# A change to a kernel

A Trainium2 kernel in raw Bass. Each change is traced through the code before it is run; then its result is given, and at the end why.

## The inputs

From the reference program:

~~~python
kernel_name = 'mk_dlrm_tower_d1_rec_r8_a422c8'
~~~

The reference program's inputs, by name, type and shape:

~~~text
r_dense_x: float32 [512, 128]
ids: int32 [512, 26]
tbl_0: float32 [125000, 128]
tbl_1: float32 [12500, 128]
tbl_2: float32 [12500, 128]
tbl_3: float32 [1250, 128]
tbl_4: float32 [1250, 128]
tbl_5: float32 [1000, 128]
tbl_6: float32 [1000, 128]
tbl_7: float32 [12500, 128]
tbl_8: float32 [12500, 128]
tbl_9: float32 [12500, 128]
tbl_10: float32 [12500, 128]
tbl_11: float32 [1000, 128]
tbl_12: float32 [1000, 128]
tbl_13: float32 [12500, 128]
tbl_14: float32 [1250, 128]
tbl_15: float32 [1250, 128]
tbl_16: float32 [1000, 128]
tbl_17: float32 [1000, 128]
tbl_18: float32 [1000, 128]
tbl_19: float32 [1000, 128]
tbl_20: float32 [1250, 128]
tbl_21: float32 [12500, 128]
tbl_22: float32 [1250, 128]
tbl_23: float32 [1250, 128]
tbl_24: float32 [1250, 128]
tbl_25: float32 [1250, 128]
W_top1: float32 [479, 512]
b_top1: float32 [512]
W_top2: float32 [512, 256]
b_top2: float32 [256]
W_top3: float32 [256, 1]
~~~

## The kernel

This version passes the check below.

~~~python
import numpy as np
import concourse.bass as bass
from concourse import mybir
from contextlib import ExitStack
B = 512
D = 128
F = 26
NF = F + 1
PAIRS = NF * (NF - 1) // 2
H1, H2 = 512, 256
P = 128
QP = 32
QUADS = P // QP
PICKED = [5, 6, 11, 12]
GATHERED = [f for f in range(F) if f not in PICKED]
VECTORS = GATHERED + [F] + PICKED
PICKED_ROWS = 1000
PICK_K = 8
PICK_P = PICKED_ROWS // PICK_K
TILE_B = 128
TURNS = B // TILE_B
UNIT_B = 64
UNITS = TILE_B // UNIT_B
FPG = P // UNIT_B
GATHERS = len(GATHERED) // FPG
SLOTS = UNITS * GATHERS
GPT = 4
TPT = -(-GATHERS // GPT)
TILES = UNITS * TPT
ET_BANKS = 2
HALF = len(PICKED) // 2
CLASS_B = UNIT_B // QUADS
GW = 28
JB = GW // QUADS
N1 = H1 // P
N2 = H2 // P
LAST = TURNS - 1
def interaction_kernel(nc, x, ids, base, picked_ids, picked_row, picked_tables, table, w1z, w1x, b1, w2, b2, w3, out):
    fp32 = mybir.dt.float32
    bf16 = mybir.dt.bfloat16
    fp16 = mybir.dt.float16
    i32 = mybir.dt.int32
    ALU = mybir.AluOpType
    ACT = mybir.ActivationFunctionType
    ctx = ExitStack()
    with ctx:
        def sb(name, shape, dt=fp32):
            return ctx.enter_context(nc.sbuf_tensor(name, shape, dt))
        def pb(name, shape):
            return ctx.enter_context(nc.psum_tensor(name, shape, fp32))
        def sem(name):
            return ctx.enter_context(nc.semaphore(name))
        ids_sb = sb("ids_sb", [P, TURNS * SLOTS], i32)
        base_sb = sb("base_sb", [P, GATHERS], i32)
        idx_all = sb("idx_all", [P, (TURNS + 1) * SLOTS], i32)
        idx_now = sb("idx_now", [P, UNITS, GATHERS], i32)
        rows = sb("rows", [P, SLOTS, D])
        pid_i = sb("pid_i", [PICK_P, TURNS, len(PICKED) * TILE_B], i32)
        pid = sb("pid", [PICK_P, TURNS + 1, len(PICKED) * TILE_B], fp16)
        prow = sb("prow", [PICK_P, PICK_K])
        tab = [sb(f"tab{k}", [PICK_P, PICK_K, D]) for k in range(len(PICKED))]
        res = [sb(f"res{k}", [PICK_P, PICK_K, D]) for k in range(len(PICKED))]
        low = [sb(f"low{k}", [PICK_P, PICK_K, D], bf16) for k in range(len(PICKED))]
        onehot = [sb(f"onehot{k}", [PICK_P, PICK_K, TILE_B], bf16) for k in range(len(PICKED))]
        picked = sb("picked", [P, len(PICKED), TILE_B])
        x_rows = sb("x_rows", [P, B // P, D])
        xt = sb("xt", [P, B])
        ident = sb("ident", [P, P])
        ct = sb("ct", [P, UNITS, UNIT_B, QP])
        z = sb("z", [P, JB, TILE_B])
        w1z_sb = sb("w1z_sb", [P, JB, H1])
        w1x_sb = sb("w1x_sb", [D, H1])
        w2_sb = sb("w2_sb", [P, N1, H2])
        w3_sb = sb("w3_sb", [P, N2])
        b1_sb = sb("b1_sb", [P, N1])
        b2_sb = sb("b2_sb", [P, N2])
        h1 = sb("h1", [P, N1, TILE_B])
        h2 = sb("h2", [P, N2, TILE_B])
        y_sb = sb("y_sb", [1, B])
        p_et = [pb(f"p_et{k}", [P, 512]) for k in range(ET_BANKS)]
        p_gram = [pb(f"p_gram{u}", [P, CLASS_B, GW]) for u in range(UNITS)]
        p_pick = pb("p_pick", [P, len(PICKED), TILE_B])
        p_mlp = [pb(f"p_mlp{k}", [P, 4, TILE_B]) for k in range(3)]
        p_h1 = [p_mlp[n * 2 // N1][:, n % (N1 // 2), :] for n in range(N1)]
        p_h2 = [p_mlp[2][:, 0, :], p_mlp[0][:, 2, :]]
        p_y = p_mlp[2][0:1, 1, :]
        s_ids = sem("s_ids")
        s_prow = sem("s_prow")
        s_pid = [sem(f"s_pid{t}") for t in range(TURNS)]
        s_tab = [sem(f"s_tab{k}") for k in range(len(PICKED))]
        s_x = sem("s_x")
        s_w = sem("s_w")
        s_idx_all = sem("s_idx_all")
        s_idx = [sem(f"s_idx{u}") for u in range(UNITS)]
        s_units = sem("s_units")
        s_row = [sem(f"s_row{g}") for g in range(SLOTS)]
        s_ident = sem("s_ident")
        s_zero = sem("s_zero")
        s_pid16 = sem("s_pid16")
        s_res = [sem(f"s_res{k}") for k in range(len(PICKED))]
        s_low = [sem(f"s_low{k}") for k in range(len(PICKED))]
        s_xp = sem("s_xp")
        s_xt = sem("s_xt")
        s_onehot = [sem(f"s_onehot{k}") for k in range(len(PICKED))]
        s_picked = [sem(f"s_picked{k}") for k in range(len(PICKED))]
        s_stage = [sem(f"s_stage{h}") for h in range(2)]
        s_et = [sem(f"s_et{t}") for t in range(TILES)]
        s_ct = [sem(f"s_ct{t}") for t in range(TILES)]
        s_cx = [sem(f"s_cx{u}") for u in range(UNITS)]
        s_gram = [sem(f"s_gram{u}") for u in range(UNITS)]
        s_z_dve = [sem(f"s_z_dve{u}") for u in range(UNITS)]
        s_z_act = [sem(f"s_z_act{u}") for u in range(UNITS)]
        s_h1p = [sem(f"s_h1p{k}") for k in range(2)]
        s_h1_dve = sem("s_h1_dve")
        s_h1_act = sem("s_h1_act")
        s_h2p = sem("s_h2p")
        s_h2_dve = sem("s_h2_dve")
        s_h2_act = sem("s_h2_act")
        s_yp = sem("s_yp")
        s_y = sem("s_y")
        s_out = sem("s_out")
        block = ctx.enter_context(nc.Block())
        def done(i):
            return i + 2
        def gathers_of(t):
            return range(t * GPT, min((t + 1) * GPT, GATHERS))
        def samples_of(m):
            if isinstance(m, int) and m >= LAST:
                return slice((m - LAST) * UNIT_B, (m - LAST + 1) * UNIT_B)
            return slice(0, TILE_B)
        def top_half(t):
            return t[:].bitcast(bf16).rearrange("p k (d h) -> p k d h", h=2)[:, :, :, 1]
        def one_turn(t, i):
            return t[:, i, :] if isinstance(i, int) else t[:, bass.ds(i, 1), :].rearrange("p a n -> p (a n)")
        def copy_tiles(engine, copy, mine, i, u):
            engine.wait_ge(s_gram[u], done(i - 1))
            for t in range(TPT):
                tile = u * TPT + t
                if tile % 2 != mine:
                    continue
                engine.wait_ge(s_et[tile], done(i))
                f0, n = t * GPT * FPG, FPG * len(gathers_of(t))
                src = p_et[tile % ET_BANKS][:, 0:n * UNIT_B].rearrange("p (f s) -> p s f", s=UNIT_B)
                copy(ct[:, u, :, f0:f0 + n], src).then_inc(s_ct[tile], 1)
        def copy_z(engine, copy, i, u, classes, finished):
            engine.wait_ge(s_gram[u], done(i))
            engine.wait_ge(s_h1p[0], done(i - 1))
            for s in classes:
                for j in range(QUADS):
                    b0 = u * UNIT_B + s * CLASS_B
                    last = copy(z[QP * j:QP * (j + 1), :, b0:b0 + CLASS_B],
                                p_gram[u][QP * s:QP * (s + 1), :, JB * j:JB * (j + 1)].rearrange("p b g -> p g b"))
            last.then_inc(finished[u], 1)
        @block.sync
        def _(sp):
            sp.dma_start(ids_sb[:], ids).then_inc(s_ids, 16)
            for k in range(len(PICKED)):
                sp.dma_start(tab[k][:], picked_tables[k]).then_inc(s_tab[k], 16)
                if k == 0:
                    sp.dma_start(x_rows[:], x).then_inc(s_x, 16)
            for t in range(1, TURNS):
                sp.dma_start(pid_i[:, t, :], picked_ids[t:t + 1, :].broadcast_to([PICK_P, len(PICKED) * TILE_B]))\
                    .then_inc(s_pid[t], 16)
            sp.dma_start(w1x_sb[:], w1x).then_inc(s_w, 16)
            sp.dma_start(w1z_sb[:], w1z).then_inc(s_w, 16)
            sp.dma_start(w2_sb[:], w2).then_inc(s_w, 16)
            sp.dma_start(w3_sb[:], w3).then_inc(s_w, 16)
            sp.dma_start(b1_sb[:], b1).then_inc(s_w, 16)
            sp.dma_start(b2_sb[:], b2).then_inc(s_w, 16)
            sp.wait_ge(s_y, done(LAST + 1))
            sp.dma_start(out, y_sb[:]).then_inc(s_out, 16)
            sp.wait_ge(s_out, 16)
        @block.gpsimd
        def _(pool):
            nc.gpsimd.memset(ident[:], 0.0).then_inc(s_ident, 1)
            pool.wait_ge(s_ident, 1)
            nc.gpsimd.affine_select(out=ident[:], in_=ident[:], compare_op=ALU.not_equal, fill=1.0, base=0,
                                    pattern=[[-1, P]], channel_multiplier=1).then_inc(s_ident, 1)
            with pool.Fori(0, TURNS) as i:
                for u in range(UNITS):
                    pool.wait_ge(s_idx[u], i + 1)
                    pool.sem_inc(s_units, 1)
                    for g in range(GATHERS):
                        slot = u * GATHERS + g
                        pool.indirect_dma_start(
                            out=rows[:, slot, :], out_offset=None, in_=table,
                            in_offset=bass.IndirectOffsetOnAxis(ap=idx_now[:, u, g:g + 1], axis=0),
                        ).then_inc(s_row[slot], 16)
        @block.vector
        def _(dve):
            nc.vector.memset(idx_all[:, TURNS * SLOTS:], 0).then_inc(s_idx_all, 1)
            dve.wait_ge(s_ids, 32)
            nc.vector.tensor_tensor(
                idx_all[:, 0:TURNS * SLOTS].rearrange("p (v g) -> p v g", g=GATHERS),
                ids_sb[:].rearrange("p (v g) -> p v g", g=GATHERS),
                base_sb[:].rearrange("p (a g) -> p a g", a=1).broadcast_to([P, TURNS * UNITS, GATHERS]),
                ALU.add).then_inc(s_idx_all, 1)
            dve.wait_ge(s_idx_all, 2)
            for u in range(UNITS):
                nc.vector.tensor_copy(idx_now[:, u, :], idx_all[:, u * GATHERS:(u + 1) * GATHERS]).then_inc(s_idx[u], 1)
            nc.vector.memset(ct[:, :, :, NF:QP], 0.0).then_inc(s_zero, 1)
            nc.vector.memset(pid[:, TURNS, :], 0.0).then_inc(s_zero, 1)
            for s in [*s_ct[0::2], *s_z_dve, s_y, s_h1_dve, s_h2_dve]:
                dve.sem_inc(s, 1)
            def one_hot(i, tables):
                for k in tables:
                    now = slice(k * TILE_B, (k + 1) * TILE_B)
                    for c in range(PICK_K):
                        last = nc.vector.tensor_scalar(onehot[k][:, c, :], one_turn(pid, i)[:, now], prow[:, c:c + 1],
                                                       None, ALU.is_equal)
                    last.then_inc(s_onehot[k], 1)
            dve.wait_ge(s_prow, 16)
            dve.wait_ge(s_pid16, 1)
            for k in range(len(PICKED)):
                one_hot(0, [k])
                dve.wait_ge(s_tab[k], 16)
                nc.vector.tensor_tensor(res[k][:], tab[k][:], top_half(tab[k]), ALU.subtract).then_inc(s_res[k], 1)
                dve.wait_ge(s_res[k], 1)
                nc.vector.tensor_tensor(low[k][:], res[k][:], top_half(res[k]), ALU.subtract).then_inc(s_low[k], 1)
            def relu_h1(m):
                c = samples_of(m)
                dve.wait_ge(s_h2p, done(m - 1))
                dve.wait_ge(s_h1p[0], done(m))
                for n in range(N1 // 2):
                    last = nc.vector.tensor_scalar(h1[:, n, c], p_h1[n][:, c], b1_sb[:, n:n + 1], 0.0, ALU.add, ALU.max)
                last.then_inc(s_h1_dve, 1)
            def relu_h2(m):
                c = samples_of(m)
                dve.wait_ge(s_yp, done(m - 1))
                dve.wait_ge(s_h2p, done(m))
                nc.vector.tensor_scalar(h2[:, 0, c], p_h2[0][:, c], b2_sb[:, 0:1], 0.0, ALU.add,
                                        ALU.max).then_inc(s_h2_dve, 1)
            def copy_y(m, at):
                dve.wait_ge(s_yp, done(m))
                nc.vector.tensor_copy(y_sb[0:1, at], p_y[:, samples_of(m)]).then_inc(s_y, 1)
            def tiles(i, u, more=True):
                copy_tiles(dve, nc.vector.tensor_copy, 0, i, u)
                if more:
                    for t in range(TPT):
                        dve.wait_ge(s_et[u * TPT + t], done(i))
                    nc.vector.tensor_copy(idx_now[:, u, :], idx_all[:, bass.ds((i + 1) * SLOTS + u * GATHERS, GATHERS)])\
                        .then_inc(s_idx[u], 1)
            def products(i, u):
                copy_z(dve, nc.vector.tensor_copy, i, u, range(0, QUADS, 2), s_z_dve)
            def next_one_hot(i, tables):
                for k in tables:
                    dve.wait_ge(s_picked[k], i)
                    one_hot(i, [k])
            dve.wait_ge(s_zero, 2)
            tiles(0, 0)
            dve.wait_ge(s_pid16, TURNS)
            next_one_hot(1, range(len(PICKED)))
            dve.wait_ge(s_w, 16 * 6)
            with dve.Fori(0, LAST) as i:
                products(i, 0)
                tiles(i, 1)
                products(i, 1)
                next_one_hot(i + 2, range(HALF))
                relu_h1(i)
                next_one_hot(i + 2, range(HALF, len(PICKED)))
                relu_h2(i)
                tiles(i + 1, 0)
                copy_y(i, bass.ds(i * TILE_B, TILE_B))
            products(LAST, 0)
            relu_h1(LAST)
            relu_h2(LAST)
            copy_y(LAST, slice(LAST * TILE_B, LAST * TILE_B + UNIT_B))
            tiles(LAST, 1, more=False)
            products(LAST, 1)
            relu_h1(LAST + 1)
            relu_h2(LAST + 1)
            copy_y(LAST + 1, slice(LAST * TILE_B + UNIT_B, TURNS * TILE_B))
        @block.scalar
        def _(act):
            act.dma_start(base_sb[:], base).then_inc(s_ids, 16)
            act.dma_start(pid_i[:, 0, :], picked_ids[0:1, :].broadcast_to([PICK_P, len(PICKED) * TILE_B]))\
                .then_inc(s_pid[0], 16)
            act.dma_start(prow[:], picked_row).then_inc(s_prow, 16)
            for s in [*s_ct[1::2], *s_cx, *s_z_act, s_h1_act, s_h2_act]:
                act.sem_inc(s, 1)
            def narrow_ids(i):
                act.wait_ge(s_pid[i], 16)
                nc.scalar.copy(pid[:, i, :], pid_i[:, i, :]).then_inc(s_pid16, 1)
            def stage(i, h):
                ks = slice(h * HALF, (h + 1) * HALF)
                for k in range(h * HALF, (h + 1) * HALF):
                    act.wait_ge(s_picked[k], i + 1)
                for u in range(UNITS):
                    act.wait_ge(s_cx[u], done(i - 1))
                nc.scalar.copy(picked[:, ks, :], p_pick[:, ks, :]).then_inc(s_stage[h], 1)
            def columns(i, u):
                act.wait_ge(s_gram[u], done(i - 1))
                for h in range(2):
                    act.wait_ge(s_stage[h], i + 1)
                nc.scalar.copy(ct[:, u, :, len(GATHERED)], xt[:, bass.ds(i * TILE_B + u * UNIT_B, UNIT_B)])
                nc.scalar.copy(ct[:, u, :, len(GATHERED) + 1:NF],
                               picked[:, :, u * UNIT_B:(u + 1) * UNIT_B].rearrange("p v s -> p s v"))\
                    .then_inc(s_cx[u], 1)
            def relu_h1(m):
                c = samples_of(m)
                act.wait_ge(s_h2p, done(m - 1))
                act.wait_ge(s_h1p[1], done(m))
                for n in range(N1 // 2, N1):
                    last = nc.scalar.activation(h1[:, n, c], p_h1[n][:, c], ACT.Relu, bias=b1_sb[:, n:n + 1])
                last.then_inc(s_h1_act, 1)
            def relu_h2(m):
                c = samples_of(m)
                act.wait_ge(s_yp, done(m - 1))
                act.wait_ge(s_h2p, done(m))
                nc.scalar.activation(h2[:, 1, c], p_h2[1][:, c], ACT.Relu, bias=b2_sb[:, 1:2]).then_inc(s_h2_act, 1)
            def tiles(i, u):
                copy_tiles(act, nc.scalar.copy, 1, i, u)
            def products(i, u):
                copy_z(act, nc.scalar.copy, i, u, range(1, QUADS, 2), s_z_act)
            narrow_ids(0)
            act.wait_ge(s_xp, 1)
            nc.scalar.copy(xt[:], p_mlp[2][:].rearrange("p n b -> p (n b)")).then_inc(s_xt, 1)
            act.wait_ge(s_zero, 2)
            act.wait_ge(s_xt, 1)
            stage(0, 0)
            stage(0, 1)
            for t in range(1, TURNS):
                narrow_ids(t)
            for u in range(UNITS):
                columns(0, u)
            tiles(0, 0)
            act.wait_ge(s_w, 16 * 6)
            with act.Fori(0, LAST) as i:
                products(i, 0)
                stage(i + 1, 0)
                tiles(i, 1)
                products(i, 1)
                stage(i + 1, 1)
                for u in range(UNITS):
                    columns(i + 1, u)
                relu_h1(i)
                relu_h2(i)
                tiles(i + 1, 0)
            products(LAST, 0)
            relu_h1(LAST)
            relu_h2(LAST)
            tiles(LAST, 1)
            products(LAST, 1)
            relu_h1(LAST + 1)
            relu_h2(LAST + 1)
        @block.tensor
        def _(pe):
            for s in [*s_et, *s_gram, *s_h1p, s_h2p, s_yp]:
                pe.sem_inc(s, 1)
            def pick(i, tables):
                for k in tables:
                    if k >= HALF:
                        pe.wait_ge(s_stage[0], i + 1)
                    elif not isinstance(i, int):
                        pe.wait_ge(s_stage[1], i)
                    pe.wait_ge(s_onehot[k], i + 1)
                    for n, part in enumerate((top_half(tab[k]), top_half(res[k]), low[k])):
                        if isinstance(i, int):
                            pe.wait_ge((s_tab[k], s_res[k], s_low[k])[n], (16, 1, 1)[n])
                        for c in range(PICK_K):
                            last = nc.tensor.matmul(p_pick[:, k, :], part[:, c, :], onehot[k][:, c, :],
                                                    start=(n == 0 and c == 0), stop=(n == 2 and c == PICK_K - 1))
                    last.then_inc(s_picked[k], 1)
            def transposes(i, u):
                for t in range(TPT):
                    tile = u * TPT + t
                    before = (tile - ET_BANKS) % TILES
                    pe.wait_ge(s_ct[before], done(i) if before < tile else done(i - 1))
                    for k, g in enumerate(gathers_of(t)):
                        slot = u * GATHERS + g
                        pe.wait_ge(s_row[slot], 16 * (i + 1))
                        last = nc.tensor.transpose(p_et[tile % ET_BANKS][:, k * P:(k + 1) * P], rows[:, slot, :],
                                                   ident[:])
                    last.then_inc(s_et[tile], 1)
            def products(i, u):
                for t in range(TPT):
                    pe.wait_ge(s_ct[u * TPT + t], done(i))
                pe.wait_ge(s_cx[u], done(i))
                pe.wait_ge(s_z_dve[u], done(i - 1))
                pe.wait_ge(s_z_act[u], done(i - 1))
                for b in range(CLASS_B):
                    for s in range(QUADS):
                        v = ct[:, u, s * CLASS_B + b, :]
                        last = nc.tensor.matmul(p_gram[u][QP * s:QP * (s + 1), b, :], v, v[:, 0:GW],
                                                start=True, stop=True)
                last.then_inc(s_gram[u], 1)
            def layer1(m, units, x_at):
                c = samples_of(m)
                turn = LAST if isinstance(m, int) else m
                pe.wait_ge(s_h1_act, done(m - 1))
                for n in [*range(N1 // 2, N1), *range(N1 // 2)]:
                    if n == 0:
                        pe.wait_ge(s_h1_dve, done(m - 1))
                        pe.wait_ge(s_h2_act, done(m - 1))
                    nc.tensor.matmul(p_h1[n][:, c], w1x_sb[:, n * P:(n + 1) * P], xt[:, x_at],
                                     start=True, stop=False)
                    if n == N1 // 2:
                        for u in units:
                            pe.wait_ge(s_z_dve[u], done(turn))
                            pe.wait_ge(s_z_act[u], done(turn))
                    for g in range(JB):
                        last = nc.tensor.matmul(p_h1[n][:, c], w1z_sb[:, g, n * P:(n + 1) * P], z[:, g, c],
                                                start=False, stop=(g == JB - 1))
                    if n == N1 - 1:
                        last.then_inc(s_h1p[1], 1)
                last.then_inc(s_h1p[0], 1)
            def layer2(m):
                c = samples_of(m)
                pe.wait_ge(s_y, done(m - 1))
                pe.wait_ge(s_h1_dve, done(m))
                pe.wait_ge(s_h1_act, done(m))
                for n in range(N2):
                    for k in range(N1):
                        last = nc.tensor.matmul(p_h2[n][:, c], w2_sb[:, k, n * P:(n + 1) * P], h1[:, k, c],
                                                start=(k == 0), stop=(k == N1 - 1))
                last.then_inc(s_h2p, 1)
            def layer3(m):
                c = samples_of(m)
                pe.wait_ge(s_h2_dve, done(m))
                pe.wait_ge(s_h2_act, done(m))
                for k in range(N2):
                    last = nc.tensor.matmul(p_y[:, c], w3_sb[:, k:k + 1], h2[:, k, c],
                                            start=(k == 0), stop=(k == N2 - 1))
                last.then_inc(s_yp, 1)
            pe.wait_ge(s_ident, 2)
            pe.wait_ge(s_x, 16)
            for t in range(B // P):
                last = nc.tensor.transpose(p_mlp[2][:, t, :], x_rows[:, t, :], ident[:])
            last.then_inc(s_xp, 1)
            pick(0, range(len(PICKED)))
            transposes(0, 0)
            pe.wait_ge(s_xt, 1)
            pe.wait_ge(s_w, 16 * 6)
            with pe.Fori(0, LAST) as i:
                products(i, 0)
                pick(i + 1, range(HALF))
                transposes(i, 1)
                products(i, 1)
                pick(i + 1, range(HALF, len(PICKED)))
                layer1(i, range(UNITS), bass.ds(i * TILE_B, TILE_B))
                layer2(i)
                transposes(i + 1, 0)
                layer3(i)
            x_at = LAST * TILE_B
            products(LAST, 0)
            layer1(LAST, [0], slice(x_at, x_at + UNIT_B))
            layer2(LAST)
            layer3(LAST)
            transposes(LAST, 1)
            products(LAST, 1)
            layer1(LAST + 1, [1], slice(x_at + UNIT_B, x_at + TILE_B))
            layer2(LAST + 1)
            layer3(LAST + 1)
def kernel(**inputs):
    import concourse.bacc as bacc
    from concourse.bass_utils import run_bass_kernel_spmd
    a = {k: np.asarray(v) for k, v in inputs.items()}
    tables = [a[f"tbl_{f}"] for f in GATHERED]
    starts = np.cumsum([0] + [t.shape[0] for t in tables[:-1]])
    ids = a["ids"][:, GATHERED].reshape(B // UNIT_B, UNIT_B, GATHERS, FPG).transpose(3, 1, 0, 2)
    base = np.repeat(starts.reshape(GATHERS, FPG).T, UNIT_B, axis=0).astype(np.int32)
    low, high = np.triu_indices(NF, k=1)
    pair = np.full((NF, NF), PAIRS)
    pair[low, high] = pair[high, low] = np.arange(PAIRS)
    rows = np.full((QUADS, QP, JB), PAIRS)
    for f in range(NF):
        for g in range(f + 1, NF):
            rows[g // JB, f, g % JB] = pair[VECTORS[f], VECTORS[g]]
    w1 = a["W_top1"]
    padded = np.concatenate([w1[:PAIRS], np.zeros((1, H1), w1.dtype)])
    arrays = {
        "x": a["r_dense_x"].reshape(B // P, P, D).transpose(1, 0, 2),
        "ids": ids.reshape(P, TURNS * SLOTS),
        "base": base,
        "picked_ids": a["ids"][:, PICKED].reshape(TURNS, TILE_B, len(PICKED)).transpose(0, 2, 1).reshape(TURNS, -1),
        "picked_row": np.arange(PICKED_ROWS, dtype=np.float32).reshape(PICK_P, PICK_K),
        "picked_tables": np.stack([a[f"tbl_{f}"].reshape(PICK_P, PICK_K, D) for f in PICKED]),
        "table": np.concatenate(tables),
        "w1z": padded[rows.reshape(P, JB)],
        "w1x": w1[PAIRS:],
        "b1": a["b_top1"].reshape(N1, P).T,
        "w2": a["W_top2"].reshape(N1, P, H2).transpose(1, 0, 2),
        "b2": a["b_top2"].reshape(N2, P).T,
        "w3": a["W_top3"].reshape(N2, P).T,
    }
    arrays = {k: np.ascontiguousarray(v) for k, v in arrays.items()}
    nc = bacc.Bacc("TRN2", target_bir_lowering=False, num_devices=1)
    args = [nc.dram_tensor(k, v.shape, mybir.dt.from_np(v.dtype), kind="ExternalInput").ap() for k, v in arrays.items()]
    out = nc.dram_tensor("y", (1, B), mybir.dt.float32, kind="ExternalOutput").ap()
    interaction_kernel(nc, *args, out)
    r = run_bass_kernel_spmd(nc, [arrays], core_ids=[0])
    return r.results[0]["y"].reshape(B, 1)
~~~

## The check

Each version is built for the chip and then run in the instruction-level simulator with its race detector on. The run must end, and the outputs must be finite and agree with the reference within bounds. A version can fail by a data race, a semaphore race, a deadlock, NaN or inf, wrong values, a read of memory that it has not written, or a refusal by the build. The simulator fills memory that was never written with NaN and refuses most reads of bytes that still belong to an earlier tile.

## Change 1, to the kernel above

~~~diff
--- before.py
+++ after.py
@@ -35,6 +35,7 @@
 N1 = H1 // P
 N2 = H2 // P
 LAST = TURNS - 1
+ZEROED = 5
 def interaction_kernel(nc, x, ids, base, picked_ids, picked_row, picked_tables, table, w1z, w1x, b1, w2, b2, w3, out):
     fp32 = mybir.dt.float32
     bf16 = mybir.dt.bfloat16
@@ -64,7 +65,7 @@
         onehot = [sb(f"onehot{k}", [PICK_P, PICK_K, TILE_B], bf16) for k in range(len(PICKED))]
         picked = sb("picked", [P, len(PICKED), TILE_B])
         x_rows = sb("x_rows", [P, B // P, D])
-        xt = sb("xt", [P, B])
+        xt = sb("xt", [P, TILE_B + B])
         ident = sb("ident", [P, P])
         ct = sb("ct", [P, UNITS, UNIT_B, QP])
         z = sb("z", [P, JB, TILE_B])
@@ -76,7 +77,7 @@
         b2_sb = sb("b2_sb", [P, N2])
         h1 = sb("h1", [P, N1, TILE_B])
         h2 = sb("h2", [P, N2, TILE_B])
-        y_sb = sb("y_sb", [1, B])
+        y_sb = sb("y_sb", [1, TILE_B + B])
         p_et = [pb(f"p_et{k}", [P, 512]) for k in range(ET_BANKS)]
         p_gram = [pb(f"p_gram{u}", [P, CLASS_B, GW]) for u in range(UNITS)]
         p_pick = pb("p_pick", [P, len(PICKED), TILE_B])
@@ -96,6 +97,7 @@
         s_row = [sem(f"s_row{g}") for g in range(SLOTS)]
         s_ident = sem("s_ident")
         s_zero = sem("s_zero")
+        s_pid16_0 = sem("s_pid16_0")
         s_pid16 = sem("s_pid16")
         s_res = [sem(f"s_res{k}") for k in range(len(PICKED))]
         s_low = [sem(f"s_low{k}") for k in range(len(PICKED))]
@@ -124,10 +126,10 @@
             return i + 2
         def gathers_of(t):
             return range(t * GPT, min((t + 1) * GPT, GATHERS))
-        def samples_of(m):
-            if isinstance(m, int) and m >= LAST:
-                return slice((m - LAST) * UNIT_B, (m - LAST + 1) * UNIT_B)
-            return slice(0, TILE_B)
+        def mlp_done(i):
+            return i + 3
+        def samples(i):
+            return bass.ds((i + 1) * TILE_B, TILE_B)
         def top_half(t):
             return t[:].bitcast(bf16).rearrange("p k (d h) -> p k d h", h=2)[:, :, :, 1]
         def one_turn(t, i):
@@ -144,7 +146,7 @@
                 copy(ct[:, u, :, f0:f0 + n], src).then_inc(s_ct[tile], 1)
         def copy_z(engine, copy, i, u, classes, finished):
             engine.wait_ge(s_gram[u], done(i))
-            engine.wait_ge(s_h1p[0], done(i - 1))
+            engine.wait_ge(s_h1p[0], mlp_done(i - 1))
             for s in classes:
                 for j in range(QUADS):
                     b0 = u * UNIT_B + s * CLASS_B
@@ -167,8 +169,8 @@
             sp.dma_start(w3_sb[:], w3).then_inc(s_w, 16)
             sp.dma_start(b1_sb[:], b1).then_inc(s_w, 16)
             sp.dma_start(b2_sb[:], b2).then_inc(s_w, 16)
-            sp.wait_ge(s_y, done(LAST + 1))
-            sp.dma_start(out, y_sb[:]).then_inc(s_out, 16)
+            sp.wait_ge(s_y, mlp_done(LAST))
+            sp.dma_start(out, y_sb[:, TILE_B:]).then_inc(s_out, 16)
             sp.wait_ge(s_out, 16)
         @block.gpsimd
         def _(pool):
@@ -200,6 +202,9 @@
                 nc.vector.tensor_copy(idx_now[:, u, :], idx_all[:, u * GATHERS:(u + 1) * GATHERS]).then_inc(s_idx[u], 1)
             nc.vector.memset(ct[:, :, :, NF:QP], 0.0).then_inc(s_zero, 1)
             nc.vector.memset(pid[:, TURNS, :], 0.0).then_inc(s_zero, 1)
+            nc.vector.memset(z[:], 0.0).then_inc(s_zero, 1)
+            nc.vector.memset(h1[:], 0.0).then_inc(s_zero, 1)
+            nc.vector.memset(xt[:, 0:TILE_B], 0.0).then_inc(s_zero, 1)
             for s in [*s_ct[0::2], *s_z_dve, s_y, s_h1_dve, s_h2_dve]:
                 dve.sem_inc(s, 1)
             def one_hot(i, tables):
@@ -209,30 +214,30 @@
                         last = nc.vector.tensor_scalar(onehot[k][:, c, :], one_turn(pid, i)[:, now], prow[:, c:c + 1],
                                                        None, ALU.is_equal)
                     last.then_inc(s_onehot[k], 1)
+            dve.wait_ge(s_pid[0], 16)
+            nc.vector.tensor_copy(pid[:, 0, :], pid_i[:, 0, :]).then_inc(s_pid16_0, 1)
             dve.wait_ge(s_prow, 16)
-            dve.wait_ge(s_pid16, 1)
+            dve.wait_ge(s_pid16_0, 1)
             for k in range(len(PICKED)):
                 one_hot(0, [k])
                 dve.wait_ge(s_tab[k], 16)
                 nc.vector.tensor_tensor(res[k][:], tab[k][:], top_half(tab[k]), ALU.subtract).then_inc(s_res[k], 1)
                 dve.wait_ge(s_res[k], 1)
                 nc.vector.tensor_tensor(low[k][:], res[k][:], top_half(res[k]), ALU.subtract).then_inc(s_low[k], 1)
-            def relu_h1(m):
-                c = samples_of(m)
-                dve.wait_ge(s_h2p, done(m - 1))
-                dve.wait_ge(s_h1p[0], done(m))
+            def relu_h1(i):
+                dve.wait_ge(s_h2p, mlp_done(i - 1))
+                dve.wait_ge(s_h1p[0], mlp_done(i))
                 for n in range(N1 // 2):
-                    last = nc.vector.tensor_scalar(h1[:, n, c], p_h1[n][:, c], b1_sb[:, n:n + 1], 0.0, ALU.add, ALU.max)
+                    last = nc.vector.tensor_scalar(h1[:, n, :], p_h1[n], b1_sb[:, n:n + 1], 0.0, ALU.add, ALU.max)
                 last.then_inc(s_h1_dve, 1)
-            def relu_h2(m):
-                c = samples_of(m)
-                dve.wait_ge(s_yp, done(m - 1))
-                dve.wait_ge(s_h2p, done(m))
-                nc.vector.tensor_scalar(h2[:, 0, c], p_h2[0][:, c], b2_sb[:, 0:1], 0.0, ALU.add,
-                                        ALU.max).then_inc(s_h2_dve, 1)
-            def copy_y(m, at):
-                dve.wait_ge(s_yp, done(m))
-                nc.vector.tensor_copy(y_sb[0:1, at], p_y[:, samples_of(m)]).then_inc(s_y, 1)
+            def relu_h2(i):
+                dve.wait_ge(s_yp, mlp_done(i - 1))
+                dve.wait_ge(s_h2p, mlp_done(i))
+                nc.vector.tensor_scalar(h2[:, 0, :], p_h2[0], b2_sb[:, 0:1], 0.0, ALU.add, ALU.max)\
+                    .then_inc(s_h2_dve, 1)
+            def copy_y(i):
+                dve.wait_ge(s_yp, mlp_done(i))
+                nc.vector.tensor_copy(y_sb[0:1, samples(i)], p_y).then_inc(s_y, 1)
             def tiles(i, u, more=True):
                 copy_tiles(dve, nc.vector.tensor_copy, 0, i, u)
                 if more:
@@ -246,37 +251,36 @@
                 for k in tables:
                     dve.wait_ge(s_picked[k], i)
                     one_hot(i, [k])
-            dve.wait_ge(s_zero, 2)
+            dve.wait_ge(s_zero, ZEROED)
             tiles(0, 0)
-            dve.wait_ge(s_pid16, TURNS)
+            dve.wait_ge(s_pid16, TURNS - 1)
             next_one_hot(1, range(len(PICKED)))
             dve.wait_ge(s_w, 16 * 6)
             with dve.Fori(0, LAST) as i:
+                relu_h1(i - 1)
+                relu_h2(i - 1)
                 products(i, 0)
+                copy_y(i - 1)
                 tiles(i, 1)
                 products(i, 1)
-                next_one_hot(i + 2, range(HALF))
-                relu_h1(i)
-                next_one_hot(i + 2, range(HALF, len(PICKED)))
-                relu_h2(i)
+                next_one_hot(i + 2, range(len(PICKED)))
                 tiles(i + 1, 0)
-                copy_y(i, bass.ds(i * TILE_B, TILE_B))
+            relu_h1(LAST - 1)
+            relu_h2(LAST - 1)
             products(LAST, 0)
+            copy_y(LAST - 1)
+            tiles(LAST, 1, more=False)
+            products(LAST, 1)
             relu_h1(LAST)
             relu_h2(LAST)
-            copy_y(LAST, slice(LAST * TILE_B, LAST * TILE_B + UNIT_B))
-            tiles(LAST, 1, more=False)
-            products(LAST, 1)
-            relu_h1(LAST + 1)
-            relu_h2(LAST + 1)
-            copy_y(LAST + 1, slice(LAST * TILE_B + UNIT_B, TURNS * TILE_B))
+            copy_y(LAST)
         @block.scalar
         def _(act):
             act.dma_start(base_sb[:], base).then_inc(s_ids, 16)
             act.dma_start(pid_i[:, 0, :], picked_ids[0:1, :].broadcast_to([PICK_P, len(PICKED) * TILE_B]))\
                 .then_inc(s_pid[0], 16)
             act.dma_start(prow[:], picked_row).then_inc(s_prow, 16)
-            for s in [*s_ct[1::2], *s_cx, *s_z_act, s_h1_act, s_h2_act]:
+            for s in [*s_ct[1::2], *s_cx, *s_z_act, s_h1_act, s_h1_act, s_h2_act]:
                 act.sem_inc(s, 1)
             def narrow_ids(i):
                 act.wait_ge(s_pid[i], 16)
@@ -292,60 +296,56 @@
                 act.wait_ge(s_gram[u], done(i - 1))
                 for h in range(2):
                     act.wait_ge(s_stage[h], i + 1)
-                nc.scalar.copy(ct[:, u, :, len(GATHERED)], xt[:, bass.ds(i * TILE_B + u * UNIT_B, UNIT_B)])
+                nc.scalar.copy(ct[:, u, :, len(GATHERED)], xt[:, bass.ds((i + 1) * TILE_B + u * UNIT_B, UNIT_B)])
                 nc.scalar.copy(ct[:, u, :, len(GATHERED) + 1:NF],
                                picked[:, :, u * UNIT_B:(u + 1) * UNIT_B].rearrange("p v s -> p s v"))\
                     .then_inc(s_cx[u], 1)
-            def relu_h1(m):
-                c = samples_of(m)
-                act.wait_ge(s_h2p, done(m - 1))
-                act.wait_ge(s_h1p[1], done(m))
+            def relu_h1(i):
+                act.wait_ge(s_h2p, mlp_done(i - 1))
+                act.wait_ge(s_h1p[1], mlp_done(i))
                 for n in range(N1 // 2, N1):
-                    last = nc.scalar.activation(h1[:, n, c], p_h1[n][:, c], ACT.Relu, bias=b1_sb[:, n:n + 1])
+                    last = nc.scalar.activation(h1[:, n, :], p_h1[n], ACT.Relu, bias=b1_sb[:, n:n + 1])
                 last.then_inc(s_h1_act, 1)
-            def relu_h2(m):
-                c = samples_of(m)
-                act.wait_ge(s_yp, done(m - 1))
-                act.wait_ge(s_h2p, done(m))
-                nc.scalar.activation(h2[:, 1, c], p_h2[1][:, c], ACT.Relu, bias=b2_sb[:, 1:2]).then_inc(s_h2_act, 1)
+            def relu_h2(i):
+                act.wait_ge(s_yp, mlp_done(i - 1))
+                act.wait_ge(s_h2p, mlp_done(i))
+                nc.scalar.activation(h2[:, 1, :], p_h2[1], ACT.Relu, bias=b2_sb[:, 1:2]).then_inc(s_h2_act, 1)
             def tiles(i, u):
                 copy_tiles(act, nc.scalar.copy, 1, i, u)
             def products(i, u):
                 copy_z(act, nc.scalar.copy, i, u, range(1, QUADS, 2), s_z_act)
-            narrow_ids(0)
             act.wait_ge(s_xp, 1)
-            nc.scalar.copy(xt[:], p_mlp[2][:].rearrange("p n b -> p (n b)")).then_inc(s_xt, 1)
-            act.wait_ge(s_zero, 2)
+            nc.scalar.copy(xt[:, TILE_B:], p_mlp[2][:].rearrange("p n b -> p (n b)")).then_inc(s_xt, 1)
+            for t in range(1, TURNS):
+                narrow_ids(t)
+            act.wait_ge(s_zero, ZEROED)
             act.wait_ge(s_xt, 1)
             stage(0, 0)
             stage(0, 1)
-            for t in range(1, TURNS):
-                narrow_ids(t)
             for u in range(UNITS):
                 columns(0, u)
             tiles(0, 0)
             act.wait_ge(s_w, 16 * 6)
             with act.Fori(0, LAST) as i:
+                relu_h2(i - 1)
                 products(i, 0)
+                tiles(i, 1)
                 stage(i + 1, 0)
-                tiles(i, 1)
                 products(i, 1)
                 stage(i + 1, 1)
                 for u in range(UNITS):
                     columns(i + 1, u)
                 relu_h1(i)
-                relu_h2(i)
                 tiles(i + 1, 0)
+            relu_h2(LAST - 1)
             products(LAST, 0)
+            tiles(LAST, 1)
+            products(LAST, 1)
             relu_h1(LAST)
             relu_h2(LAST)
-            tiles(LAST, 1)
-            products(LAST, 1)
-            relu_h1(LAST + 1)
-            relu_h2(LAST + 1)
         @block.tensor
         def _(pe):
-            for s in [*s_et, *s_gram, *s_h1p, s_h2p, s_yp]:
+            for s in [*s_et, *s_gram, *s_h1p, s_h1p[1], s_h2p, s_yp]:
                 pe.sem_inc(s, 1)
             def pick(i, tables):
                 for k in tables:
@@ -384,43 +384,34 @@
                         last = nc.tensor.matmul(p_gram[u][QP * s:QP * (s + 1), b, :], v, v[:, 0:GW],
                                                 start=True, stop=True)
                 last.then_inc(s_gram[u], 1)
-            def layer1(m, units, x_at):
-                c = samples_of(m)
-                turn = LAST if isinstance(m, int) else m
-                pe.wait_ge(s_h1_act, done(m - 1))
-                for n in [*range(N1 // 2, N1), *range(N1 // 2)]:
-                    if n == 0:
-                        pe.wait_ge(s_h1_dve, done(m - 1))
-                        pe.wait_ge(s_h2_act, done(m - 1))
-                    nc.tensor.matmul(p_h1[n][:, c], w1x_sb[:, n * P:(n + 1) * P], xt[:, x_at],
-                                     start=True, stop=False)
-                    if n == N1 // 2:
-                        for u in units:
-                            pe.wait_ge(s_z_dve[u], done(turn))
-                            pe.wait_ge(s_z_act[u], done(turn))
+            def layer1(i, half):
+                pe.wait_ge((s_h1_dve, s_h1_act)[half], mlp_done(i - 1))
+                if half == 0:
+                    pe.wait_ge(s_h2_act, mlp_done(i - 1))
+                for n in range(half * N1 // 2, (half + 1) * N1 // 2):
+                    nc.tensor.matmul(p_h1[n], w1x_sb[:, n * P:(n + 1) * P], xt[:, samples(i)], start=True, stop=False)
+                    if half == 1 and n == N1 // 2:
+                        for u in range(UNITS):
+                            pe.wait_ge(s_z_dve[u], done(i))
+                            pe.wait_ge(s_z_act[u], done(i))
                     for g in range(JB):
-                        last = nc.tensor.matmul(p_h1[n][:, c], w1z_sb[:, g, n * P:(n + 1) * P], z[:, g, c],
+                        last = nc.tensor.matmul(p_h1[n], w1z_sb[:, g, n * P:(n + 1) * P], z[:, g, :],
                                                 start=False, stop=(g == JB - 1))
-                    if n == N1 - 1:
-                        last.then_inc(s_h1p[1], 1)
-                last.then_inc(s_h1p[0], 1)
-            def layer2(m):
-                c = samples_of(m)
-                pe.wait_ge(s_y, done(m - 1))
-                pe.wait_ge(s_h1_dve, done(m))
-                pe.wait_ge(s_h1_act, done(m))
+                last.then_inc(s_h1p[half], 1)
+            def layer2(i):
+                pe.wait_ge(s_y, mlp_done(i - 1))
+                pe.wait_ge(s_h1_dve, mlp_done(i))
+                pe.wait_ge(s_h1_act, mlp_done(i))
                 for n in range(N2):
                     for k in range(N1):
-                        last = nc.tensor.matmul(p_h2[n][:, c], w2_sb[:, k, n * P:(n + 1) * P], h1[:, k, c],
+                        last = nc.tensor.matmul(p_h2[n], w2_sb[:, k, n * P:(n + 1) * P], h1[:, k, :],
                                                 start=(k == 0), stop=(k == N1 - 1))
                 last.then_inc(s_h2p, 1)
-            def layer3(m):
-                c = samples_of(m)
-                pe.wait_ge(s_h2_dve, done(m))
-                pe.wait_ge(s_h2_act, done(m))
+            def layer3(i):
+                pe.wait_ge(s_h2_dve, mlp_done(i))
+                pe.wait_ge(s_h2_act, mlp_done(i))
                 for k in range(N2):
-                    last = nc.tensor.matmul(p_y[:, c], w3_sb[:, k:k + 1], h2[:, k, c],
-                                            start=(k == 0), stop=(k == N2 - 1))
+                    last = nc.tensor.matmul(p_y, w3_sb[:, k:k + 1], h2[:, k, :], start=(k == 0), stop=(k == N2 - 1))
                 last.then_inc(s_yp, 1)
             pe.wait_ge(s_ident, 2)
             pe.wait_ge(s_x, 16)
@@ -431,26 +422,28 @@
             transposes(0, 0)
             pe.wait_ge(s_xt, 1)
             pe.wait_ge(s_w, 16 * 6)
+            pe.wait_ge(s_zero, ZEROED)
             with pe.Fori(0, LAST) as i:
                 products(i, 0)
+                layer1(i - 1, 0)
+                layer2(i - 1)
+                layer3(i - 1)
+                transposes(i, 1)
                 pick(i + 1, range(HALF))
-                transposes(i, 1)
                 products(i, 1)
                 pick(i + 1, range(HALF, len(PICKED)))
-                layer1(i, range(UNITS), bass.ds(i * TILE_B, TILE_B))
-                layer2(i)
+                layer1(i, 1)
                 transposes(i + 1, 0)
-                layer3(i)
-            x_at = LAST * TILE_B
             products(LAST, 0)
-            layer1(LAST, [0], slice(x_at, x_at + UNIT_B))
+            layer1(LAST - 1, 0)
+            layer2(LAST - 1)
+            layer3(LAST - 1)
+            transposes(LAST, 1)
+            products(LAST, 1)
+            layer1(LAST, 1)
+            layer1(LAST, 0)
             layer2(LAST)
             layer3(LAST)
-            transposes(LAST, 1)
-            products(LAST, 1)
-            layer1(LAST + 1, [1], slice(x_at + UNIT_B, x_at + TILE_B))
-            layer2(LAST + 1)
-            layer3(LAST + 1)
 def kernel(**inputs):
     import concourse.bacc as bacc
     from concourse.bass_utils import run_bass_kernel_spmd
~~~

### Trace

1. Hunks in order.
- `ZEROED = 5` is new. `xt` and `y_sb` grow to `TILE_B + B` columns. `s_pid16_0` is new.
- `samples_of` goes. `mlp_done(i) = i + 3` and `samples(i)` (128 columns from `(i+1)*128`) arrive.
- `copy_z` waits `s_h1p[0]` at `mlp_done(i - 1)`. The store waits `s_y` at `mlp_done(LAST)` and reads `y_sb[:, TILE_B:]`.
- Vector: memsets of `z`, `h1`, `xt[:, 0:TILE_B]`; it now narrows `pid[:, 0, :]`. `relu_h1(i-1)`, `relu_h2(i-1)` and `copy_y(i-1)` run one trip late.
- Scalar: an extra `s_h1_act` increment; `narrow_ids(1..3)` moves up; `relu_h2(i-1)` opens the loop; `stage(i+1,0)` follows `tiles(i,1)`.
- Tensor: an extra `s_h1p[1]` increment; `layer1` is split into halves; half 0, `layer2` and `layer3` run one trip late. The split last turn becomes one full turn.

2. Preset values. `s_h1p[0]`, `s_h2p`, `s_yp`, `s_y`, `s_h1_dve`, `s_h2_dve` and `s_h2_act` start at 1. `s_h1p[1]` and `s_h1_act` start at 2, because half 1 on the tensor and scalar engines has no turn -1. Since `mlp_done(-2)` is 1 and `mlp_done(-1)` is 2, a stage that runs from turn -1 needs 1 and one that runs from turn 0 needs 2. The presets match.

3. Trip i=0, turn -1. `layer1(-1, 0)` waits `s_h1_dve` >= 1 and `s_h2_act` >= 1, both preset. It reads `xt[:, 0:128]`, `z` and weights. Who wrote those? `pe.wait_ge(s_zero, ZEROED)` covers all five vector memsets (two old, three new), and `s_w` covers weights. It raises `s_h1p[0]` to 2. Vector `relu_h1(-1)` needs exactly 2 there and `s_h2p` >= 1, then makes `s_h1_dve` 2. `layer2(-1)` needs `s_y` >= 1, `s_h1_dve` >= 2, `s_h1_act` >= 2. It reads `h1[:, 2:4]`, which are memset zeros. `s_h2p` becomes 2; both `relu_h2(-1)` halves fill `h2`, and `layer3(-1)` follows. All values are finite, and the dummy result goes to `y_sb[0:1, 0:128]`, which the store skips. No unwritten read.

4. Can the scalar engine overwrite the zeroed `h1` halves too early? `relu_h1(0)` waits `s_h2p` >= `mlp_done(-1)` = 2, so `layer2(-1)` has finished. Against the memset itself, scalar waits `s_zero` at 5. The same wait orders scalar writes of `z`; vector also waits 5 before its own. Scalar's `xt[:, TILE_B:]` is disjoint from the memset. Closed.

5. Is `z` held until half 0 reads it? Turn i's `z` is read by `layer1(i, 1)` in trip i and `layer1(i, 0)` in trip i+1. The next write, `products(i+1, 0)`, waits `s_h1p[0]` >= i+3. That semaphore starts at 1 and `layer1(i, 0)` is its (i+2)-th increment, giving i+3. Half 1 precedes it in the tensor queue, and the Trainium skill (TensorE page) says MATMULs start and complete in program order. Half 0 has no `s_z` wait of its own; half 1 of the same turn, earlier in the queue, waits both engines for both units. Closed.

6. PSUM banks. `p_h1[0:2]` and `p_h2[1]` lie in `p_mlp[0]`, `p_h1[2:4]` in `p_mlp[1]`, `p_h2[0]` and `p_y` in `p_mlp[2]`. The PSUM page makes even disjoint columns in one bank and quadrant collide, so each pair needs an order.
- `layer1(i-1, 0)` into bank 0: `s_h1_dve` and `s_h2_act` at `mlp_done(i-2)` finish both old readers.
- `layer2(i-1)` into banks 0 and 2: `s_h1_dve` at `mlp_done(i-1)` ends the vector read of bank 0; `s_y` at `mlp_done(i-2)` ends `copy_y`, after vector `relu_h2(i-2)`, which `layer3(i-2)` had waited for.
- `layer3(i-1)` into bank 2 waits `s_h2_dve`. Its later successor in bank 2 is the next `layer2`, covered by `s_y`.
- Scalar `relu_h2` in bank 0 meets no vector read: vector `relu_h1(i)` needs `layer1(i, 0)`, which waited `s_h2_act`.
- `layer1(i, 1)` into bank 1 waits `s_h1_act` >= i+2, that is `relu_h1(i-1)`.
- The initial scalar read of bank 2 is ended by `pe.wait_ge(s_xt, 1)`.
Accumulation groups run one after another, so one group's start clears no open group's bits.

7. A deadlock from the new order, middle trip i=1? GATHERS is 11, so TPT is 3 and TILES is 6. Tensor `products(1,0)` needs tiles 0..2 and columns, produced at the end of trip 0. `layer1(0,0)` needs presets plus turn -1 increments. Vector enters with `relu_h1(0)`, `relu_h2(0)`, and scalar with `relu_h2(0)`; these only need tensor work before `layer3(0)`. Then both copy `z` from gram 0, already complete. `transposes(1,1)`: tile 3 needs `s_ct[1]`, tile 4 `s_ct[2]`, both from trip 0; tile 5 needs scalar's `s_ct[3]` for this turn, and scalar reaches `tiles(1,1)` without `stage` before it. So moving picks after the transposes is matched by moving `stage` after `tiles`.

8. Continuing trip 1: `pick(2, 0..1)` needs `s_onehot` 3, from trip 0's `next_one_hot(2)`, and `s_stage[1]` 2, from trip 0. Scalar `stage(2,0)` then proceeds, followed by `products(1,1)`. Tensor `products(1,1)` precedes upper `pick`, which needs `s_stage[0]` >= 3, given before scalar's `products(1,1)`. `stage(2,1)`, `columns(2,u)`, then `relu_h1(1)` need upper picks and `layer1(1,1)`; that layer needs only completed `z` and old counts. Vector's `next_one_hot(3)` waits for all picks, then `tiles(2,0)` frees tile 0 for tensor tile 2. No cycle.

9. `p_pick` bank: lower picks wait for the prior `stage(.,1)`; upper picks wait for this turn's `stage(.,0)`; the stages wait the picks. Reordering leaves that alternation.

10. Startup. Vector waits `s_pid[0]`, narrows turn 0 into fp16 and waits `s_pid16_0` before using it. IDs below 1000 are exact in fp16. Scalar now adds three to `s_pid16`, and vector waits `TURNS - 1` = 3, the whole count. The moved `narrow_ids(1..3)` depend only on sync-queue DMAs, which wait for nothing. `stage(0,0)` needs `pick(0,0..1)`, whose inputs come from vector before its `tiles(0,0)`; the upper picks then run. It closes.

11. Tail, LAST=3. `layer1(3,1)`, then half 0 with `s_h1_dve` >= 5: preset 1 plus turns -1..2 gives 5. `s_h2_act` likewise. Scalar `relu_h1(3)` needs `s_h1p[1]` >= 6 = 2+4 and `s_h2p` >= 5 = 1+4. `layer2(3)` needs `s_y` >= 5, after `copy_y(2)`. The store needs 6 = 1 + five copies, on the final one. No partial-count wait there.

12. Indices. `samples(3)` is columns 512..639 of 640; `samples(-1)` starts at 0. `columns(3,1)` starts at 4*128+64 = 576 and ends at 640. `x` sits from column 128, so turn i reads `(i+1)*128`, right in both users. Trip i=0 forms `i - 1` and `i - 2` only inside sums that end at 1 or more, or at offset 0. The new operands are plain SBUF memsets, a vector cast copy, and whole-slot PSUM reads, all permitted. Growth is 1 KiB per partition.

13. Weighing: no fault emerged. The riskiest new access is the half-0 read of `z` one trip late, closed by `engine.wait_ge(s_h1p[0], mlp_done(i - 1))`. Remaining doubt lies in the loop-value arithmetic with `i - 1` and in an order missed among many queues. The forecast is a pass.

Verdict before the run: it passes the check (chance of passing: 90 in 100).

### Result

The version passed the check.

## Why change 1 passed

A near version failed with a semaphore race:

~~~text
SemaphoreRace: Activation (I-474) increments semaphore 140:s_pid16 from 1 to 2 and is not ordered after DVE (I-181)'s wait for it >= 1, which can be met by DVE (I-178) (incremented it to 1) and also by this update: on hardware the wait may pass after either.
~~~

From that version to this one:

~~~diff
--- before.py
+++ after.py
@@ -98,4 +98,5 @@
         s_ident = sem("s_ident")
         s_zero = sem("s_zero")
+        s_pid16_0 = sem("s_pid16_0")
         s_pid16 = sem("s_pid16")
         s_res = [sem(f"s_res{k}") for k in range(len(PICKED))]
@@ -215,7 +216,7 @@
                     last.then_inc(s_onehot[k], 1)
             dve.wait_ge(s_pid[0], 16)
-            nc.vector.tensor_copy(pid[:, 0, :], pid_i[:, 0, :]).then_inc(s_pid16, 1)
+            nc.vector.tensor_copy(pid[:, 0, :], pid_i[:, 0, :]).then_inc(s_pid16_0, 1)
             dve.wait_ge(s_prow, 16)
-            dve.wait_ge(s_pid16, 1)
+            dve.wait_ge(s_pid16_0, 1)
             for k in range(len(PICKED)):
                 one_hot(0, [k])
@@ -253,5 +254,5 @@
             dve.wait_ge(s_zero, ZEROED)
             tiles(0, 0)
-            dve.wait_ge(s_pid16, TURNS)
+            dve.wait_ge(s_pid16, TURNS - 1)
             next_one_hot(1, range(len(PICKED)))
             dve.wait_ge(s_w, 16 * 6)
~~~

The place where the near version broke was the start-up conversion of `pid`. The change moves turn 0 from the scalar engine to the vector engine, while scalar still converts turns 1 to 3 and increments `s_pid16`.

In the near version both engines incremented `s_pid16`. The vector engine's wait for >= 1 could be met by its own copy (I-178) or by a scalar increment, and the message names Activation I-474, from 1 to 2, as unordered after that wait I-181. The rule comes from the message: a wait must not be one that can also be met by an increment ordered neither after the wait nor after the increments that it counts. Had a scalar increment come first, the wait would not have proved that `pid[:, 0, :]` was written before `one_hot` read it.

Here the vector copy ends in `.then_inc(s_pid16_0, 1)` and `dve.wait_ge(s_pid16_0, 1)` has that one producer. `s_pid16` keeps three increments, all from scalar, and `dve.wait_ge(s_pid16, TURNS - 1)` asks for all three. In the kernel before the change, scalar made all four increments in its own order, so the first was turn 0.

The late half of layer 1 holds as well: `engine.wait_ge(s_h1p[0], mlp_done(i - 1))` keeps `z` until it has been read.

The trace in hindsight. The forecast was right. Step 10 meets the near version's risk: it separates `s_pid16_0` from `s_pid16` and counts three scalar increments against `TURNS - 1` = 3, though it does not name the race that a shared semaphore would cause. Steps 3, 5 and 6 close the delayed turn, `z` and the PSUM banks. Step 13 ranked the `z` read as riskiest; the near run failed at the `pid` semaphore. The pass settles, for the simulator, step 13's doubts about `i - 1` arithmetic and a missed order; a chip was not run.

To carry over. When one of several conversions moves to another engine, check that an early partial-count wait on their shared semaphore cannot be met by the other engine's increments, and recount the later full-count wait.
